# Vision transformer layer: patch embedding, contextual-position attention, mixture-of-experts feed-forward

A Trainium2 kernel in raw Bass, and a series of changes to it. Each change is traced through the code, then its result is given.

The kernel handles 64 images in G = 22 groups of three, so each group has ROWS = 111 token rows, and the last group overlaps the one before it and stores only its final image. Five engine streams run side by side: `sync` loads images and stores results, `gpsimd` regroups patches and computes powers, `tensor` does matmuls and transposes, `scalar` evacuates PSUM and evaluates tanh and exp, and `vector` does the elementwise work. Inside the loops, the first half of group t is interleaved with the feed-forward part of group t - 1. All buffers are fixed, and hand-counted semaphores order the hand-overs, inside the loops with counts that grow with the group index. The result path runs from `ps_acc` through `res2` and `out_sb` to `out`, ordered by `ffn_done`, `res2_done`, `out_ready` and `stored`.

## The inputs

The reference program's inputs, by name, type and shape:

~~~text
x: float32 [64, 3, 96, 96]
L0_tok_W: float32 [256, 768]
L0_tok_b: float32 [256]
L0_tok_cls_token: float32 [1, 1, 256]
L0_tok_pos_embed: float32 [1, 37, 256]
L0_attn_Wq: float32 [256, 1024]
L0_attn_Wkv: float32 [256, 2048]
L0_attn_Wout: float32 [1024, 256]
L0_attn_b_out: float32 [256]
L0_attn_pos_emb: float32 [64, 64]
L0_ffn_router_w: float32 [256, 8]
L0_ffn_gate_w: float32 [8, 256, 256]
L0_ffn_up_w: float32 [8, 256, 256]
L0_ffn_down_w: float32 [8, 256, 256]
L0_ffn_shared_gate_w: float32 [256, 512]
L0_ffn_shared_up_w: float32 [256, 512]
L0_ffn_shared_down_w: float32 [512, 256]
~~~

## The kernel

This version passes the check below.

~~~python
from contextlib import ExitStack
import concourse.bass as bass
from concourse import mybir
ALU = mybir.AluOpType
ACT = mybir.ActivationFunctionType
F32 = mybir.dt.float32
I16 = mybir.dt.int16
U32 = mybir.dt.uint32
AX_X = mybir.AxisListType.X
def vit_tower(nc, x, tok_w, tok_b, cls_token, pos_embed, wq, wkv, wout, b_out, cope_emb,
              router_w, gate_w, up_w, down_w, sh_gate_w, sh_up_w, sh_down_w, out):
    P = 128
    IMGS, CH, SIDE, _ = x.shape
    EMB, PD = tok_w.shape
    TOK = pos_embed.shape[1]
    PATCH = 16
    NPH = SIDE // PATCH
    KE = EMB // P
    KP = PD // P
    INNER = wq.shape[1]
    DH = cope_emb.shape[0]
    HEADS = INNER // DH
    FT = INNER // P
    NEXP, _, FF = gate_w.shape
    SH = sh_gate_w.shape[1] // FF
    NFF = SH + NEXP
    TPG = 3
    ROWS = TPG * TOK
    G = -(-IMGS // TPG)
    XR = TPG * CH * NPH
    NPAT = TPG * NPH * NPH
    SL = TOK + 2
    HB = HEADS // 2
    SCALE = float(DH) ** -0.5
    RNE = 12582912.0
    EPS = 1e-5
    SHIFTS = [32, 16, 8, 4, 2]
    assert TOK + 1 < 64 and FF == 256 and EMB == 256 and ROWS <= P
    with ExitStack() as ctx:
        def sb(name, shape, dt=F32):
            return ctx.enter_context(nc.sbuf_tensor(name, shape, dt))
        def sem(name):
            return ctx.enter_context(nc.semaphore(name))
        tokT = sb("tokT", [P, KP, EMB])
        wq_sb = sb("wq_sb", [P, KE, INNER])
        wkv_sb = sb("wkv_sb", [P, KE, 2 * INNER])
        wout_sb = sb("wout_sb", [P, FT, EMB])
        gu_sb = sb("gu_sb", [P, NEXP, KE, 2, FF])
        down_sb = sb("down_sb", [P, NEXP, KE, EMB])
        sgu_sb = sb("sgu_sb", [P, SH, KE, 2, FF])
        sdown_sb = sb("sdown_sb", [P, SH * KE, EMB])
        rw_sb = sb("rw_sb", [P, KE, NEXP])
        bout_b = sb("bout_b", [P, EMB])
        pe_nat = sb("pe_nat", [TOK + 2, EMB])
        posT = sb("posT", [P, KE, TOK + 2])
        cope_nat = sb("cope_nat", [P, DH])
        ident = sb("ident", [P, P])
        same_img = sb("same_img", [P, TPG, TOK])
        cope_bd = sb("cope_bd", [P, 2, SL])
        posb = sb("posb", [P, KE, TOK])
        scan_keep = sb("scan_keep", [P, HEADS, SL])
        iota8 = sb("iota8", [P, NEXP])
        neg_half = sb("neg_half", [P, 1])
        x_sb = sb("x_sb", [XR, PATCH * SIDE])
        xp_sb = sb("xp_sb", [XR, NPH, PATCH * PATCH])
        patT = sb("patT", [P, 2, NPH, XR])
        hT = sb("hT", [P, KE, TPG, TOK])
        htok = sb("htok", [P, EMB])
        qD = sb("qD", [P, FT, TPG, ROWS])
        qT = sb("qT", [P, FT, TPG, TOK])
        kBD = sb("kBD", [P, FT, TPG, 2, TOK])
        v_sb = sb("v_sb", [P, INNER])
        th = sb("th", [P, HEADS, TOK])
        simS = sb("simS", [P, HEADS, TOK])
        gate = sb("gate", [P, HEADS, SL])
        u = sb("u", [P, HEADS, SL])
        rr = sb("rr", [P, HEADS, SL])
        dI = sb("dI", [P, HEADS, SL], I16)
        dE = sb("dE", [P, HEADS, SL], I16)
        bit = sb("bit", [P, len(SHIFTS), HEADS, SL], I16)
        q = rr
        qpos = sb("qpos", [P, HEADS, TOK], I16)
        nb = sb("nb", [P, HEADS, TOK])
        lg = sb("lg", [P, HEADS, TOK])
        attn = sb("attn", [P, HEADS, TPG, TOK])
        mx = sb("mx", [P, HEADS])
        w_nat = attn[:].rearrange("p h b j -> p (h b j)")[:, :KE * PD].rearrange("p (t d) -> p t d", t=KE)
        den = sb("den", [P, HEADS])
        rden = sb("rden", [P, HEADS])
        attnT = sb("attnT", [P, HEADS, ROWS])
        up = attnT[:].rearrange("p h r -> p (h r)")[:, :HEADS * SL].rearrange("p (h a) -> p h a", a=SL)
        o_sb = sb("o_sb", [P, INNER])
        oT = sb("oT", [P, FT, ROWS])
        res1 = sb("res1", [P, EMB])
        h1 = sb("h1", [P, EMB])
        h1T = sb("h1T", [P, KE, ROWS])
        st1 = sb("st1", [P, 6])
        mv1 = sb("mv1", [P, 2])
        ve1 = sb("ve1", [P, 1])
        rs1 = sb("rs1", [P, 1])
        st2 = sb("st2", [P, 6])
        mv2 = sb("mv2", [P, 2])
        ve2 = sb("ve2", [P, 1])
        rs2 = sb("rs2", [P, 1])
        rmax = sb("rmax", [P, 1])
        rlg = sb("rlg", [P, NEXP])
        rexp = sb("rexp", [P, NEXP])
        rsum = sb("rsum", [P, 1])
        rinv = sb("rinv", [P, 1])
        rsc = sb("rsc", [P, NEXP])
        top = sb("top", [P, 8])
        topi = sb("topi", [P, 8], U32)
        topf = sb("topf", [P, 8])
        c1 = sb("c1", [P, NEXP])
        c2 = sb("c2", [P, NEXP])
        comb = sb("comb", [P, NEXP])
        thg = sb("thg", [P, 2, FF])
        sg = sb("sg", [P, 2, FF])
        hid = sb("hid", [P, 2, FF])
        hidT = sb("hidT", [P, 2, KE, ROWS])
        res2 = sb("res2", [P, EMB])
        out_sb = sb("out_sb", [P, EMB])
        ps_g = ctx.enter_context(nc.psum_tensor("ps_g", [P, 2, 512], F32))
        ps_t = ctx.enter_context(nc.psum_tensor("ps_t", [P, 2, 512], F32))
        ps_e = ctx.enter_context(nc.psum_tensor("ps_e", [P, 2, 512], F32))
        ps_s = ctx.enter_context(nc.psum_tensor("ps_s", [P, 512], F32))
        ps_acc = ctx.enter_context(nc.psum_tensor("ps_acc", [P, 512], F32))
        w_tok = sem("w_tok")
        w_q = sem("w_q")
        w_kv = sem("w_kv")
        w_o = sem("w_o")
        w_ffn = sem("w_ffn")
        w_small = sem("w_small")
        zeroed = sem("zeroed")
        consts = sem("consts")
        setup_t = sem("setup_t")
        setup_sb = sem("setup_sb")
        tables = sem("tables")
        x_in = sem("x_in")
        xp_ready = sem("xp_ready")
        qT_ready = sem("qT_ready")
        xt_done = sem("xt_done")
        xt_sb = sem("xt_sb")
        emb_done = sem("emb_done")
        hT_ready = sem("hT_ready")
        qk_done = sem("qk_done")
        qk_sb = sem("qk_sb")
        sim_done = sem("sim_done")
        tanh_sb = sem("tanh_sb")
        sim_sb = sem("sim_sb")
        cope_done = sem("cope_done")
        v_done = sem("v_done")
        v_ready = sem("v_ready")
        ht_done = sem("ht_done")
        ht_sb = sem("ht_sb")
        htok_ready = sem("htok_ready")
        logits = sem("logits")
        attn_ready = sem("attn_ready")
        at_done = sem("at_done")
        at_sb = sem("at_sb")
        o_done = sem("o_done")
        o_ready = sem("o_ready")
        ot_done = sem("ot_done")
        ot_sb = sem("ot_sb")
        proj_done = sem("proj_done")
        res1_done = sem("res1_done")
        var1 = sem("var1")
        rstd1 = sem("rstd1")
        h1_ready = sem("h1_ready")
        h1t_done = sem("h1t_done")
        h1t_sb = sem("h1t_sb")
        rout_done = sem("rout_done")
        rlg_ready = sem("rlg_ready")
        rexp_ready = sem("rexp_ready")
        gu_done = sem("gu_done")
        thg_ready = sem("thg_ready")
        hid_ready = sem("hid_ready")
        hidt_done = sem("hidt_done")
        hidt_sb = sem("hidt_sb")
        ffn_done = sem("ffn_done")
        res2_done = sem("res2_done")
        var2 = sem("var2")
        rstd2 = sem("rstd2")
        out_ready = sem("out_ready")
        stored = sem("stored")
        dve_attn = sem("dve_attn")
        dve_ffn = sem("dve_ffn")
        DVE_ATTN = 26
        DVE_FFN = 21
        def first(g):
            return isinstance(g, int) and g == 0
        x_rows = x.rearrange("b c (r i) w -> (b c r) (i w)", i=PATCH)
        out_rows = out.rearrange("b t e -> (b t) e")
        def apart(eng):
            eng.nop(nofuse=True)
        def diagonal(ap):
            dims = list(ap.ap)
            step, n = dims[-2]
            return bass.AP(ap.tensor, ap.offset, dims[:-2] + [[step + TOK, n], [dims[-1][0], TOK]])
        block = ctx.enter_context(nc.Block())
        @block.sync
        def _(sp):
            def load_x(g, row):
                if not first(g):
                    sp.wait_ge(xp_ready, g)
                sp.dma_start(x_sb[:, :], x_rows[bass.ds(row, XR), :]).then_inc(x_in, 16)
            def store(g, row, lo, hi):
                sp.wait_ge(out_ready, g + 1)
                n = (hi - lo) // 16 * 16
                sp.dma_start(out_rows[bass.ds(row, n), :], out_sb[lo:lo + n, :]).then_inc(stored, 16)
                sp.dma_start(out_rows[bass.ds(row + n, hi - lo - n), :], out_sb[lo + n:hi, :]).then_inc(stored, 16)
            sp.dma_start(w_nat[:, :, :], tok_w.rearrange("(t p) d -> p t d", p=P)).then_inc(w_tok, 16)
            load_x(0, 0)
            sp.dma_start(pe_nat[:TOK, :], pos_embed[0]).then_inc(w_small, 16)
            sp.dma_start(pe_nat[TOK:TOK + 1, :], tok_b.rearrange("(a e) -> a e", a=1)).then_inc(w_small, 16)
            sp.dma_start(pe_nat[TOK + 1:, :], cls_token[0]).then_inc(w_small, 16)
            for h in range(2):
                sp.dma_start(cope_nat[DH * h:DH * h + DH, :], cope_emb).then_inc(w_small, 16)
            sp.dma_start(wq_sb[:, :, :], wq.rearrange("(t p) n -> p t n", p=P)).then_inc(w_q, 16)
            sp.dma_start(wkv_sb[:, :, :], wkv.rearrange("(t p) n -> p t n", p=P)).then_inc(w_kv, 16)
            sp.dma_start(wout_sb[:, :, :], wout.rearrange("(t p) n -> p t n", p=P)).then_inc(w_o, 16)
            sp.dma_start(bout_b[:, :], b_out.partition_broadcast(P)).then_inc(w_o, 16)
            sp.dma_start(rw_sb[:, :, :], router_w.rearrange("(t p) e -> p t e", p=P)).then_inc(w_ffn, 16)
            for t in range(KE):
                rows = slice(P * t, P * t + P)
                for j, w in enumerate((sh_gate_w, sh_up_w)):
                    sp.dma_start(sgu_sb[:, :, t, j, :], w[rows, :].rearrange("p (s f) -> p s f", f=FF)
                                 ).then_inc(w_ffn, 16)
                for j, w in enumerate((gate_w, up_w)):
                    sp.dma_start(gu_sb[:, :, t, j, :], w[:, rows, :].rearrange("e p f -> p e f")
                                 ).then_inc(w_ffn, 16)
                sp.dma_start(down_sb[:, :, t, :], down_w[:, rows, :].rearrange("e p n -> p e n")
                             ).then_inc(w_ffn, 16)
            sp.dma_start(sdown_sb[:, :, :], sh_down_w.rearrange("(t p) n -> p t n", p=P)).then_inc(w_ffn, 16)
            load_x(1, XR)
            with sp.Fori(2, G - 1) as t:
                load_x(t, t * XR)
                store(t - 2, (t - 2) * ROWS, 0, ROWS)
            load_x(G - 1, (IMGS - TPG) * CH * NPH)
            store(G - 3, (G - 3) * ROWS, 0, ROWS)
            store(G - 2, (G - 2) * ROWS, 0, ROWS)
            done = (G - 1) * TPG
            store(G - 1, done * TOK, (done - IMGS + TPG) * TOK, ROWS)
            sp.wait_ge(stored, 32 * G + 1)
        N_W_FFN = 16 * (2 + 5 * KE)
        @block.gpsimd
        def _(pool):
            for buf in (qD, kBD, cope_bd, gate):
                nc.gpsimd.memset(buf[:], 0.0).then_inc(zeroed, 1)
            nc.gpsimd.memset(scan_keep[:], 1.0).then_inc(consts, 1)
            nc.gpsimd.memset(ident[:], 1.0).then_inc(consts, 1)
            nc.gpsimd.memset(same_img[:], 1.0).then_inc(consts, 1)
            nc.gpsimd.memset(neg_half[:], -0.5).then_inc(consts, 1)
            nc.gpsimd.iota(iota8[:], pattern=[[1, NEXP]], base=0, channel_multiplier=0,
                           allow_small_or_imprecise_dtypes=True).then_inc(consts, 1)
            pool.wait_ge(consts, 5)
            nc.gpsimd.affine_select(out=ident[:], in_=ident[:], compare_op=ALU.is_equal, fill=0.0, base=0,
                                    pattern=[[-1, P]], channel_multiplier=1).then_inc(consts, 1)
            nc.gpsimd.affine_select(out=same_img[:], in_=same_img[:], compare_op=ALU.is_ge, fill=0.0, base=0,
                                    pattern=[[-TOK, TPG], [0, TOK]], channel_multiplier=1).then_inc(consts, 1)
            nc.gpsimd.memset(scan_keep[:, :, SL - 1:SL], 0.0).then_inc(consts, 1)
            pool.wait_ge(consts, 8)
            nc.gpsimd.affine_select(out=same_img[:], in_=same_img[:], compare_op=ALU.is_ge, fill=0.0,
                                    base=TOK - 1, pattern=[[TOK, TPG], [0, TOK]],
                                    channel_multiplier=-1).then_inc(consts, 1)
            def regroup(g):
                pool.wait_ge(x_in, g * 16 + 16)
                if not first(g):
                    pool.wait_ge(xt_done, g * 2)
                apart(pool)
                nc.gpsimd.tensor_copy(xp_sb[:, :, :].rearrange("p r (i w) -> p r i w", w=PATCH),
                                      x_sb[:, :].rearrange("p (i r w) -> p r i w", r=NPH, w=PATCH)
                                      ).then_inc(xp_ready, 1)
            def stage1(g):
                for s in range(2):
                    pool.wait_ge(qk_sb, g * 4 + s + 1)
                    apart(pool)
                    for f in range(4 * s, 4 * s + 4):
                        ins = nc.gpsimd.tensor_copy(qT[:, f], diagonal(qD[:, f]))
                    ins.then_inc(qT_ready, 1)
                pool.wait_ge(ht_sb, g + 1)
                if first(g):
                    pool.wait_ge(w_o, 32)
                nc.gpsimd.tensor_tensor(htok[:ROWS], htok[:ROWS], bout_b[:ROWS], ALU.add).then_inc(htok_ready, 1)
            def norm(g, var, ve, rs, rstd):
                pool.wait_ge(var, g + 1)
                nc.gpsimd.tensor_tensor(rs[:ROWS], ve[:ROWS], neg_half[:ROWS], ALU.pow).then_inc(rstd, 1)
            regroup(0)
            stage1(0)
            regroup(1)
            norm(0, var1, ve1, rs1, rstd1)
            with pool.Fori(1, G - 1) as t:
                stage1(t)
                regroup(t + 1)
                norm(t - 1, var2, ve2, rs2, rstd2)
                norm(t, var1, ve1, rs1, rstd1)
            stage1(G - 1)
            norm(G - 2, var2, ve2, rs2, rstd2)
            norm(G - 1, var1, ve1, rs1, rstd1)
            norm(G - 1, var2, ve2, rs2, rstd2)
        @block.tensor
        def _(pe):
            def stage1(g):
                pe.wait_ge(xp_ready, g + 1)
                apart(pe)
                for half in range(2):
                    for c in range(NPH):
                        mm = nc.tensor.transpose(ps_g[:, half, c * XR:(c + 1) * XR],
                                                 xp_sb[:, c, P * half:P * half + P], ident[:XR, :XR])
                    mm.then_inc(xt_done, 1)
                pe.wait_ge(xt_sb, g * 2 + 2)
                pt = patT[:, :, :, :].rearrange("p h c (b k r) -> p h c b k r", b=TPG, k=CH)
                for m in range(KE):
                    for k in range(KP):
                        mm = nc.tensor.matmul(ps_t[:, 0, m * NPAT:(m + 1) * NPAT], tokT[:, k, m * P:(m + 1) * P],
                                              pt[:, k % 2, :, :, k // 2, :], start=(k == 0), stop=(k == KP - 1))
                mm.then_inc(emb_done, 1)
                pe.wait_ge(hT_ready, (g + 1) * KE)
                if first(g):
                    pe.wait_ge(w_q, 16)
                    pe.wait_ge(w_kv, 16)
                banks = [ps_t[:, 1], ps_g[:, 0], ps_g[:, 1], ps_t[:, 0]]
                for s, bank in enumerate(banks):
                    w = wq_sb if s < 2 else wkv_sb
                    for f in range(4):
                        c = (4 * (s % 2) + f) * P
                        for k in range(KE):
                            mm = nc.tensor.matmul(bank[:, f * ROWS:(f + 1) * ROWS], w[:, k, c:c + P],
                                                  hT[:, k], start=(k == 0), stop=(k == KE - 1))
                    mm.then_inc(qk_done, 1)
                pe.wait_ge(qk_sb, g * 4 + 4)
                for s, bank in enumerate([ps_t[:, 1], ps_g[:, 0]]):
                    for f in range(4):
                        for b in range(TPG):
                            mm = nc.tensor.matmul(bank[:ROWS, f * 2 * TOK:(f + 1) * 2 * TOK],
                                                  qD[:, 4 * s + f, b], kBD[:, 4 * s + f, b],
                                                  start=(b == 0), stop=(b == TPG - 1))
                    mm.then_inc(sim_done, 1)
                for s, bank in enumerate([ps_g[:, 1], ps_t[:, 0]]):
                    for k in range(KE):
                        mm = nc.tensor.matmul(bank[:ROWS], hT[:, k],
                                              wkv_sb[:, k, INNER + 512 * s:INNER + 512 * s + 512],
                                              start=(k == 0), stop=(k == KE - 1))
                    mm.then_inc(v_done, 1)
                pe.wait_ge(sim_sb, g * 2 + 1)
                for k in range(KE):
                    mm = nc.tensor.transpose(ps_t[:ROWS, 1, k * P:(k + 1) * P],
                                             hT[:, k].rearrange("p b t -> p (b t)"), ident[:])
                mm.then_inc(ht_done, 1)
                pe.wait_ge(qT_ready, g * 2 + 2)
                for f in range(FT):
                    c = f % 4 * 2 * SL
                    mm = nc.tensor.matmul(ps_e[:ROWS, f // 4, c:c + 2 * SL], qT[:, f], cope_bd[:, :, :],
                                          start=True, stop=True)
                mm.then_inc(cope_done, 1)
            def stage2(g):
                pe.wait_ge(attn_ready, g + 1)
                for s in range(4):
                    bank = (ps_g[:, s] if s < 2 else ps_t[:, s - 2])
                    for i in range(4):
                        mm = nc.tensor.transpose(bank[:ROWS, i * ROWS:(i + 1) * ROWS], attn[:ROWS, 4 * s + i],
                                                 ident[:ROWS, :ROWS])
                    mm.then_inc(at_done, 1)
                pe.wait_ge(v_ready, g * 2 + 2)
                for h in range(HEADS):
                    if h % 4 == 0:
                        pe.wait_ge(at_sb, g * 4 + h // 4 + 1)
                    mm = nc.tensor.matmul(ps_e[:ROWS, h // HB, h % HB * DH:h % HB * DH + DH], attnT[:ROWS, h],
                                          v_sb[:ROWS, h * DH:h * DH + DH], start=True, stop=True)
                    if h % HB == HB - 1:
                        mm.then_inc(o_done, 1)
                for s in range(2):
                    pe.wait_ge(o_ready, g * 2 + s + 1)
                    for f in range(4):
                        c = (4 * s + f) * P
                        mm = nc.tensor.transpose(ps_g[:, s, f * ROWS:(f + 1) * ROWS], o_sb[:ROWS, c:c + P],
                                                 ident[:ROWS, :ROWS])
                    mm.then_inc(ot_done, 1)
                if first(g):
                    pe.wait_ge(w_o, 32)
                for f in range(FT):
                    if f % 4 == 0:
                        pe.wait_ge(ot_sb, g * 2 + f // 4 + 1)
                    mm = nc.tensor.matmul(ps_s[:ROWS, :EMB], oT[:, f], wout_sb[:, f, :],
                                          start=(f == 0), stop=(f == FT - 1))
                mm.then_inc(proj_done, 1)
            def ffn(f, after):
                pe.wait_ge(h1_ready, f + 1)
                if after is not None:
                    pe.wait_ge(sim_sb, after * 2 + 2)
                for k in range(KE):
                    mm = nc.tensor.transpose(ps_g[:, 0, k * ROWS:(k + 1) * ROWS], h1[:ROWS, k * P:(k + 1) * P],
                                             ident[:ROWS, :ROWS])
                mm.then_inc(h1t_done, 1)
                pe.wait_ge(h1t_sb, f + 1)
                for k in range(KE):
                    mm = nc.tensor.matmul(ps_s[:ROWS, :NEXP], h1T[:, k], rw_sb[:, k, :],
                                          start=(k == 0), stop=(k == KE - 1))
                mm.then_inc(rout_done, 1)
                if after is not None:
                    pe.wait_ge(v_ready, after * 2 + 2)
                    pe.wait_ge(ht_sb, after + 1)
                pe.wait_ge(res2_done, f + 1)
                def gate_up(i):
                    w = sgu_sb[:, i] if i < SH else gu_sb[:, i - SH]
                    for k in range(KE):
                        mm = nc.tensor.matmul(ps_g[:ROWS, (i + 1) % 2], h1T[:, k], w[:, k],
                                              start=(k == 0), stop=(k == KE - 1))
                    mm.then_inc(gu_done, 1)
                gate_up(0)
                gate_up(1)
                for i in range(NFF):
                    pe.wait_ge(hid_ready, f * NFF + i + 1)
                    for k in range(KE):
                        mm = nc.tensor.transpose(ps_t[:, i % 2, k * ROWS:(k + 1) * ROWS],
                                                 hid[:ROWS, i % 2, k * P:(k + 1) * P], ident[:ROWS, :ROWS])
                    mm.then_inc(hidt_done, 1)
                    if i + 2 < NFF:
                        gate_up(i + 2)
                    pe.wait_ge(hidt_sb, f * NFF + i + 1)
                    for k in range(KE):
                        w = sdown_sb[:, i * KE + k] if i < SH else down_sb[:, i - SH, k]
                        mm = nc.tensor.matmul(ps_acc[:ROWS, :EMB], hidT[:, i % 2, k], w,
                                              start=(i == 0 and k == 0), stop=(i == NFF - 1 and k == KE - 1))
                mm.then_inc(ffn_done, 1)
            pe.wait_ge(w_tok, 16)
            pe.wait_ge(consts, 9)
            for s, bank in enumerate([ps_g[:, 0], ps_g[:, 1], ps_t[:, 0]]):
                for j in range(2):
                    for m in range(KE):
                        mm = nc.tensor.transpose(bank[:, j * EMB + m * P:j * EMB + m * P + P],
                                                 w_nat[:, m, (2 * s + j) * P:(2 * s + j + 1) * P], ident[:])
                mm.then_inc(setup_t, 1)
            pe.wait_ge(w_small, 80)
            for m in range(KE):
                mm = nc.tensor.transpose(ps_t[:, 1, m * (TOK + 2):(m + 1) * (TOK + 2)],
                                         pe_nat[:, m * P:(m + 1) * P], ident[:TOK + 2, :TOK + 2])
            mm.then_inc(setup_t, 1)
            pe.wait_ge(setup_sb, 3)
            pe.wait_ge(tables, 7)
            pe.wait_ge(zeroed, 4)
            stage1(0)
            stage2(0)
            pe.wait_ge(w_ffn, N_W_FFN)
            with pe.Fori(1, G) as t:
                stage1(t)
                ffn(t - 1, t)
                stage2(t)
            ffn(G - 1, None)
        @block.scalar
        def _(act):
            def stage1(g):
                for half in range(2):
                    act.wait_ge(xt_done, g * 2 + half + 1)
                    nc.scalar.copy(patT[:, half], ps_g[:, half, :NPH * XR].rearrange("p (c n) -> p c n", n=XR)
                                   ).then_inc(xt_sb, 1)
                banks = [ps_t[:, 1], ps_g[:, 0], ps_g[:, 1], ps_t[:, 0]]
                for s, bank in enumerate(banks):
                    act.wait_ge(qk_done, g * 4 + s + 1)
                    src = bank[:, :4 * ROWS].rearrange("p (f b t) -> p f b t", f=4, b=TPG)
                    if s < 2:
                        nc.scalar.copy(diagonal(qD[:, 4 * s:4 * s + 4]), src).then_inc(qk_sb, 1)
                    else:
                        dst = kBD[:, 4 * (s - 2):4 * (s - 2) + 4]
                        nc.scalar.copy(dst[:DH, :, :, 0], src[:DH])
                        nc.scalar.copy(dst[DH:, :, :, 1], src[DH:]).then_inc(qk_sb, 1)
                for s, bank in enumerate([ps_t[:, 1], ps_g[:, 0]]):
                    act.wait_ge(sim_done, g * 2 + s + 1)
                    src = bank[:ROWS, :HB * TOK].rearrange("p (h j) -> p h j", j=TOK)
                    nc.scalar.activation(th[:ROWS, HB * s:HB * s + HB], src, ACT.Tanh, scale=0.5 * SCALE
                                         ).then_inc(tanh_sb, 1)
                    nc.scalar.mul(simS[:ROWS, HB * s:HB * s + HB], src, SCALE).then_inc(sim_sb, 1)
                for s, bank in enumerate([ps_g[:, 1], ps_t[:, 0]]):
                    act.wait_ge(v_done, g * 2 + s + 1)
                    nc.scalar.copy(v_sb[:ROWS, 512 * s:512 * s + 512], bank[:ROWS]).then_inc(v_ready, 1)
                act.wait_ge(ht_done, g + 1)
                if not first(g):
                    act.wait_ge(res1_done, g)
                nc.scalar.copy(htok[:ROWS], ps_t[:ROWS, 1, :EMB]).then_inc(ht_sb, 1)
            def stage2(g):
                for s in range(2):
                    act.wait_ge(ot_done, g * 2 + s + 1)
                    nc.scalar.copy(oT[:, 4 * s:4 * s + 4],
                                   ps_g[:, s, :4 * ROWS].rearrange("p (f r) -> p f r", f=4)).then_inc(ot_sb, 1)
            def softmax_exp(g):
                act.wait_ge(logits, g + 1)
                nc.scalar.activation(attn[:ROWS], lg[:ROWS].unsqueeze(2).to_broadcast([ROWS, HEADS, TPG, TOK]),
                                     ACT.Exp).then_inc(attn_ready, 1)
            def ffn(f, g):
                act.wait_ge(h1t_done, f + 1)
                nc.scalar.copy(h1T[:], ps_g[:, 0, :KE * ROWS].rearrange("p (k r) -> p k r", k=KE)
                               ).then_inc(h1t_sb, 1)
                def gate_tanh(i):
                    act.wait_ge(gu_done, f * NFF + i + 1)
                    nc.scalar.activation(thg[:ROWS, i % 2], ps_g[:ROWS, (i + 1) % 2, :FF], ACT.Tanh, scale=0.5
                                         ).then_inc(thg_ready, 1)
                gate_tanh(0)
                act.wait_ge(rlg_ready, f + 1)
                nc.scalar.activation(rexp[:ROWS], rlg[:ROWS], ACT.Exp, accum_out=rsum[:ROWS]
                                     ).then_inc(rexp_ready, 1)
                gate_tanh(1)
                for i in range(NFF):
                    act.wait_ge(hidt_done, f * NFF + i + 1)
                    nc.scalar.copy(hidT[:, i % 2], ps_t[:, i % 2, :KE * ROWS].rearrange("p (k r) -> p k r", k=KE)
                                   ).then_inc(hidt_sb, 1)
                    if i + 2 < NFF:
                        gate_tanh(i + 2)
                    if i == NFF - 1 and g is not None:
                        softmax_exp(g)
            act.wait_ge(setup_t, 3)
            for s, bank in enumerate([ps_g[:, 0], ps_g[:, 1], ps_t[:, 0]]):
                nc.scalar.copy(tokT[:, 2 * s:2 * s + 2], bank.rearrange("p (j e) -> p j e", j=2)
                               ).then_inc(setup_sb, 1)
            act.wait_ge(zeroed, 4)
            stage1(0)
            softmax_exp(0)
            stage2(0)
            with act.Fori(1, G) as t:
                stage1(t)
                ffn(t - 1, t)
                stage2(t)
            ffn(G - 1, None)
        @block.vector
        def _(dve):
            class Steps:
                def __init__(self, sem, per):
                    self.sem, self.per, self.n = sem, per, 0
                def did(self, ins):
                    ins.then_inc(self.sem, 1)
                    self.n += 1
                def settle(self, g):
                    dve.wait_ge(self.sem, g * self.per + self.n)
                def end(self):
                    assert self.n == self.per, (self.n, self.per)
                    self.n = 0
            A = Steps(dve_attn, DVE_ATTN)
            F = Steps(dve_ffn, DVE_FFN)
            V = nc.vector
            def embed(g):
                dve.wait_ge(emb_done, g + 1)
                for m in range(KE):
                    src = ps_t[:, 0, m * NPAT:(m + 1) * NPAT].rearrange("p (c b r) -> p c b r", c=NPH, b=TPG)
                    dst = hT[:, m, :, 1:].rearrange("p b (r c) -> p c b r", c=NPH)
                    pos = posb[:, m, 1:].rearrange("p (r c) -> p c r", c=NPH).unsqueeze(2).to_broadcast(
                        [P, NPH, TPG, NPH])
                    V.tensor_tensor(dst, src, pos, ALU.add).then_inc(hT_ready, 1)
            table = ps_e[:ROWS, :, :HB * SL].rearrange("p s (h a) -> p s h a", a=SL)
            def split(t, a0, a1):
                return t[:ROWS, :, a0:a1].rearrange("p (s h) a -> p s h a", s=2)
            def flat(t):
                return t[:ROWS].rearrange("p h a -> p (h a)")
            def cope(g, part):
                if part == 0:
                    dve.wait_ge(tanh_sb, g * 2 + 2)
                    A.did(V.tensor_scalar(gate[:ROWS, :, 1:1 + TOK], th[:ROWS], -0.5, 0.5, ALU.mult, ALU.add))
                if part == 1:
                    A.settle(g)
                    A.did(V.tensor_tensor_scan(flat(u)[:, ::-1], flat(scan_keep)[:, ::-1], flat(gate)[:, ::-1],
                                               0.0, ALU.mult, ALU.add))
                if part == 2:
                    A.settle(g)
                    A.did(V.tensor_scalar(flat(rr), flat(u), RNE, -RNE, ALU.add, ALU.add))
                    A.settle(g)
                    A.did(V.tensor_tensor(flat(up), flat(u), flat(rr), ALU.is_gt))
                    A.settle(g)
                    A.did(V.tensor_tensor(flat(dI), flat(rr), flat(up), ALU.add))
                if part == 3:
                    A.settle(g)
                    A.did(V.tensor_scalar(flat(dE), flat(dI), 62, None, ALU.bitwise_and))
                    for n, d in enumerate(SHIFTS):
                        ins = V.tensor_scalar(bit[:ROWS, n].rearrange("p h a -> p (h a)"), flat(dI), d, None,
                                              ALU.bitwise_and)
                    A.did(ins)
                    A.settle(g)
                    A.did(V.tensor_tensor(flat(q), flat(u), flat(dE), ALU.subtract))
                if part == 4:
                    dve.wait_ge(cope_done, g + 1)
                    for n, d in enumerate(SHIFTS):
                        A.settle(g)
                        apart(dve)
                        A.did(V.copy_predicated(table[:, :, :, 0:SL - d], split(bit[:, n], 0, SL - d),
                                                table[:, :, :, d:SL]))
                if part == 5:
                    A.settle(g)
                    A.did(V.tensor_scalar(qpos[:ROWS], q[:ROWS, :, 1:1 + TOK], 0.0, None, ALU.is_gt))
                    A.did(V.tensor_copy(split(nb, 0, TOK), table[:, :, :, 0:TOK]))
                    A.settle(g)
                    apart(dve)
                    A.did(V.copy_predicated(split(nb, 0, TOK), split(qpos, 0, TOK), table[:, :, :, 2:2 + TOK]))
                    A.did(V.tensor_scalar(flat(q).bitcast(U32), flat(q).bitcast(U32), 0x7FFFFFFF, None,
                                          ALU.bitwise_and))
                if part == 6:
                    centre = table[:, :, :, 1:1 + TOK]
                    A.settle(g)
                    A.did(V.tensor_tensor(split(nb, 0, TOK), split(nb, 0, TOK), centre, ALU.subtract))
                    A.settle(g)
                    A.did(V.tensor_tensor(nb[:ROWS], q[:ROWS, :, 1:1 + TOK], nb[:ROWS], ALU.mult))
                    A.settle(g)
                    A.did(V.tensor_tensor(split(nb, 0, TOK), split(nb, 0, TOK), centre, ALU.add))
                if part == 7:
                    dve.wait_ge(sim_sb, g * 2 + 2)
                    A.settle(g)
                    A.did(V.tensor_tensor(nb[:ROWS], nb[:ROWS], simS[:ROWS], ALU.add))
                    A.settle(g)
                    A.did(V.tensor_reduce(mx[:ROWS], nb[:ROWS], AX_X, ALU.max))
                    A.settle(g)
                    V.tensor_tensor(lg[:ROWS], nb[:ROWS], mx[:ROWS].unsqueeze(2).to_broadcast([ROWS, HEADS, TOK]),
                                    ALU.subtract).then_inc(logits, 1)
            def attention(g):
                dve.wait_ge(attn_ready, g + 1)
                A.did(V.tensor_reduce(den[:ROWS], attn[:ROWS, :, 0], AX_X, ALU.add))
                A.settle(g)
                A.did(V.reciprocal(rden[:ROWS], den[:ROWS]))
                keep = same_img[:ROWS].rearrange("p b j -> p (b j)").unsqueeze(1).to_broadcast([ROWS, 4, ROWS])
                for s in range(4):
                    bank = (ps_g[:, s] if s < 2 else ps_t[:, s - 2])
                    dve.wait_ge(at_done, g * 4 + s + 1)
                    V.tensor_tensor(attnT[:ROWS, 4 * s:4 * s + 4],
                                    bank[:ROWS, :4 * ROWS].rearrange("p (h r) -> p h r", h=4), keep, ALU.mult
                                    ).then_inc(at_sb, 1)
                A.settle(g)
                for s in range(2):
                    dve.wait_ge(o_done, g * 2 + s + 1)
                    scale = rden[:ROWS, HB * s:HB * s + HB].unsqueeze(2).to_broadcast([ROWS, HB, DH])
                    V.tensor_tensor(o_sb[:ROWS, 512 * s:512 * s + 512].rearrange("p (h d) -> p h d", d=DH),
                                    ps_e[:ROWS, s].rearrange("p (h d) -> p h d", d=DH), scale, ALU.mult
                                    ).then_inc(o_ready, 1)
            def norm1(g):
                dve.wait_ge(proj_done, g + 1)
                dve.wait_ge(htok_ready, g + 1)
                V.tensor_tensor(res1[:ROWS], ps_s[:ROWS, :EMB], htok[:ROWS], ALU.add).then_inc(res1_done, 1)
                dve.wait_ge(res1_done, g + 1)
                A.did(V.bn_stats(st1[:ROWS], res1[:ROWS]))
                A.settle(g)
                apart(dve)
                A.did(V.bn_aggr(mv1[:ROWS], st1[:ROWS]))
                A.settle(g)
                V.tensor_scalar(ve1[:ROWS], mv1[:ROWS, 1:2], EPS, None, ALU.add).then_inc(var1, 1)
                dve.wait_ge(rstd1, g + 1)
                V.tensor_scalar(h1[:ROWS], res1[:ROWS], mv1[:ROWS, 0:1], rs1[:ROWS], ALU.subtract, ALU.mult
                                ).then_inc(h1_ready, 1)
                A.end()
            def router(f, part):
                if part == 0:
                    dve.wait_ge(rout_done, f + 1)
                    F.did(V.tensor_reduce(rmax[:ROWS], ps_s[:ROWS, :NEXP], AX_X, ALU.max))
                    F.settle(f)
                    V.tensor_scalar(rlg[:ROWS], ps_s[:ROWS, :NEXP], rmax[:ROWS], None, ALU.subtract
                                    ).then_inc(rlg_ready, 1)
                if part == 1:
                    dve.wait_ge(rexp_ready, f + 1)
                    F.did(V.reciprocal(rinv[:ROWS], rsum[:ROWS]))
                    F.settle(f)
                    F.did(V.tensor_scalar(rsc[:ROWS], rexp[:ROWS], rinv[:ROWS], 0.5, ALU.mult, ALU.mult))
                    F.settle(f)
                    apart(dve)
                    F.did(V.max(top[:ROWS], rsc[:ROWS]))
                    F.settle(f)
                    apart(dve)
                    F.did(V.max_index(topi[:ROWS], top[:ROWS], rsc[:ROWS]))
                    F.settle(f)
                    F.did(V.tensor_copy(topf[:ROWS], topi[:ROWS]))
                    F.settle(f)
                    F.did(V.tensor_scalar(c1[:ROWS], iota8[:ROWS], topf[:ROWS, 0:1], top[:ROWS, 0:1],
                                          ALU.is_equal, ALU.mult))
                    F.did(V.tensor_scalar(c2[:ROWS], iota8[:ROWS], topf[:ROWS, 1:2], top[:ROWS, 1:2],
                                          ALU.is_equal, ALU.mult))
                    F.settle(f)
                    F.did(V.tensor_tensor(comb[:ROWS], c1[:ROWS], c2[:ROWS], ALU.add))
                    F.settle(f)
            def hidden(f, i):
                bank = ps_g[:ROWS, (i + 1) % 2]
                dve.wait_ge(thg_ready, f * NFF + i + 1)
                F.did(V.scalar_tensor_tensor(sg[:ROWS, i % 2], thg[:ROWS, i % 2], 1.0, bank[:, :FF],
                                             ALU.add, ALU.mult))
                F.settle(f)
                weight = 0.5 if i < SH else comb[:ROWS, i - SH:i - SH + 1]
                V.scalar_tensor_tensor(hid[:ROWS, i % 2], sg[:ROWS, i % 2], weight, bank[:, FF:],
                                       ALU.mult, ALU.mult).then_inc(hid_ready, 1)
            def norm2(f):
                dve.wait_ge(ffn_done, f + 1)
                V.tensor_tensor(res2[:ROWS], ps_acc[:ROWS, :EMB], h1[:ROWS], ALU.add).then_inc(res2_done, 1)
                dve.wait_ge(res2_done, f + 2)
                F.did(V.bn_stats(st2[:ROWS], res2[:ROWS]))
                F.settle(f)
                apart(dve)
                F.did(V.bn_aggr(mv2[:ROWS], st2[:ROWS]))
                F.settle(f)
                V.tensor_scalar(ve2[:ROWS], mv2[:ROWS, 1:2], EPS, None, ALU.add).then_inc(var2, 1)
                dve.wait_ge(rstd2, f + 1)
                dve.wait_ge(stored, 32 * f + 1)
                V.tensor_scalar(out_sb[:ROWS], res2[:ROWS], mv2[:ROWS, 0:1], rs2[:ROWS], ALU.subtract, ALU.mult
                                ).then_inc(out_ready, 1)
                F.end()
            def ffn(f, g):
                router(f, 0)
                hidden(f, 0)
                router(f, 1)
                for i in range(1, NFF):
                    hidden(f, i)
                    if g is not None and i <= 8:
                        cope(g, i - 1)
            dve.wait_ge(setup_t, 4)
            dve.wait_ge(zeroed, 4)
            V.tensor_copy(posT[:], ps_t[:, 1, :KE * (TOK + 2)].rearrange("p (m t) -> p m t", m=KE)
                          ).then_inc(tables, 1)
            dve.wait_ge(tables, 1)
            for m in range(KE):
                V.tensor_scalar(posb[:, m, 1:], posT[:, m, 1:TOK], posT[:, m, TOK:TOK + 1], None, ALU.add
                                ).then_inc(tables, 1)
                V.tensor_tensor(hT[:, m, :, 0:1], posT[:, m, 0:1].unsqueeze(1).to_broadcast([P, TPG, 1]),
                                posT[:, m, TOK + 1:].unsqueeze(1).to_broadcast([P, TPG, 1]), ALU.add
                                ).then_inc(tables, 1)
            for h in range(2):
                part = slice(DH * h, DH * h + DH)
                V.tensor_copy(cope_bd[part, h, :], cope_nat[part, SL - 1::-1]).then_inc(tables, 1)
            V.memset(res2[:], 0.0).then_inc(res2_done, 1)
            V.memset(out_sb[:], 0.0).then_inc(stored, 1)
            dve.wait_ge(consts, 9)
            dve.wait_ge(tables, 7)
            embed(0)
            for part in range(8):
                cope(0, part)
            attention(0)
            norm1(0)
            with dve.Fori(1, G) as t:
                embed(t)
                ffn(t - 1, t)
                norm2(t - 1)
                attention(t)
                norm1(t)
            ffn(G - 1, None)
            norm2(G - 1)
_INS = ['x', 'L0_tok_W', 'L0_tok_b', 'L0_tok_cls_token', 'L0_tok_pos_embed', 'L0_attn_Wq', 'L0_attn_Wkv',
        'L0_attn_Wout', 'L0_attn_b_out', 'L0_attn_pos_emb', 'L0_ffn_router_w', 'L0_ffn_gate_w', 'L0_ffn_up_w',
        'L0_ffn_down_w', 'L0_ffn_shared_gate_w', 'L0_ffn_shared_up_w', 'L0_ffn_shared_down_w']
_OUTS = [((64, 37, 256), 'float32')]
def kernel(**inputs):
    import numpy as _np
    import concourse.bacc as _bacc
    from concourse import mybir as _mybir
    from concourse.bass_utils import run_bass_kernel_spmd as _run
    nc = _bacc.Bacc("TRN2", target_bir_lowering=False, num_devices=1)
    arrays, args = {}, []
    for name in _INS:
        a = _np.ascontiguousarray(inputs[name])
        arrays[f"in_{name}_dram"] = a
        args.append(nc.dram_tensor(f"in_{name}_dram", a.shape, _mybir.dt.from_np(a.dtype), kind="ExternalInput").ap())
    for i, (shape, dtype) in enumerate(_OUTS):
        dt = _mybir.dt.from_np(_np.dtype(dtype))
        args.append(nc.dram_tensor(f"out_{i}_dram", shape, dt, kind="ExternalOutput").ap())
    vit_tower(nc, *args)
    r = _run(nc, [arrays], core_ids=[0])
    got = tuple(r.results[0][f"out_{i}_dram"] for i in range(len(_OUTS)))
    return got[0]
~~~

## The check

Each version is built for the chip and then run in the instruction-level simulator with its race detector on. The run must end, and the outputs must be finite and agree with the reference within bounds. A version can fail by a data race (a PSUM bank conflict among them), a semaphore race, a deadlock, NaN or inf, wrong values, a read of memory that it has not written, or a refusal by the build. The simulator fills memory that was never written with NaN and refuses most reads of bytes that still belong to an earlier tile.

## Change 1, to the kernel above

~~~diff
--- before.py
+++ after.py
@@ -241,7 +241,7 @@
             store(G - 2, (G - 2) * ROWS, 0, ROWS)
             done = (G - 1) * TPG
             store(G - 1, done * TOK, (done - IMGS + TPG) * TOK, ROWS)
-            sp.wait_ge(stored, 32 * G + 1)
+            sp.wait_ge(stored, 32 * G)
         N_W_FFN = 16 * (2 + 5 * KE)
         @block.gpsimd
         def _(pool):
@@ -400,7 +400,7 @@
                 if after is not None:
                     pe.wait_ge(v_ready, after * 2 + 2)
                     pe.wait_ge(ht_sb, after + 1)
-                pe.wait_ge(res2_done, f + 1)
+                pe.wait_ge(res2_done, f)
                 def gate_up(i):
                     w = sgu_sb[:, i] if i < SH else gu_sb[:, i - SH]
                     for k in range(KE):
@@ -680,7 +680,7 @@
             def norm2(f):
                 dve.wait_ge(ffn_done, f + 1)
                 V.tensor_tensor(res2[:ROWS], ps_acc[:ROWS, :EMB], h1[:ROWS], ALU.add).then_inc(res2_done, 1)
-                dve.wait_ge(res2_done, f + 2)
+                dve.wait_ge(res2_done, f + 1)
                 F.did(V.bn_stats(st2[:ROWS], res2[:ROWS]))
                 F.settle(f)
                 apart(dve)
@@ -688,7 +688,7 @@
                 F.settle(f)
                 V.tensor_scalar(ve2[:ROWS], mv2[:ROWS, 1:2], EPS, None, ALU.add).then_inc(var2, 1)
                 dve.wait_ge(rstd2, f + 1)
-                dve.wait_ge(stored, 32 * f + 1)
+                dve.wait_ge(stored, 32 * f)
                 V.tensor_scalar(out_sb[:ROWS], res2[:ROWS], mv2[:ROWS, 0:1], rs2[:ROWS], ALU.subtract, ALU.mult
                                 ).then_inc(out_ready, 1)
                 F.end()
@@ -714,8 +714,6 @@
             for h in range(2):
                 part = slice(DH * h, DH * h + DH)
                 V.tensor_copy(cope_bd[part, h, :], cope_nat[part, SL - 1::-1]).then_inc(tables, 1)
-            V.memset(res2[:], 0.0).then_inc(res2_done, 1)
-            V.memset(out_sb[:], 0.0).then_inc(stored, 1)
             dve.wait_ge(consts, 9)
             dve.wait_ge(tables, 7)
             embed(0)
~~~

The change removes the start-up memsets of `res2` and `out_sb` with their increments of `res2_done` and `stored`, and lowers by one every wait on those two semaphores. Two things are to be checked: whether each lowered wait still names the count that its own producer reaches, and whether every element of `res2` and `out_sb` that is read has been written without the memsets.

`res2_done` is now raised by the add into `res2` in `norm2`, by 1 per call, so the add of `norm2(f)` takes it from f to f + 1. The wait before `V.bn_stats` names f + 1 and needs that very add. `pe.wait_ge(res2_done, f)` needs the adds up to `norm2(f - 1)`, which have read `ps_acc` before `ffn(f)` restarts it. `stored` rises by the two DMAs of each `store`, 32 a call. At `32 * f`, `norm2(f)` needs all f earlier stores, and store f is held behind `out_ready` at f + 1, so none of its increments can stand in for an earlier one. The last wait is 704 = 22 × 32, the full total.

`res2` is read as `res2[:ROWS]`, rows 0 to 110, which the add has just written. `store` reads `out_sb` within rows 0 to 110, in its last call rows 74 to 110, after `out_ready` at g + 1. The write to `out_sb[:ROWS]` that gives this count covers those rows, so the memsets supplied no byte that is read.

Verdict: it passes the check.

Result: the version passed the check.

## Change 2, on top of change 1

~~~diff
--- before.py
+++ after.py
@@ -241,7 +241,7 @@
             store(G - 2, (G - 2) * ROWS, 0, ROWS)
             done = (G - 1) * TPG
             store(G - 1, done * TOK, (done - IMGS + TPG) * TOK, ROWS)
-            sp.wait_ge(stored, 32 * G)
+            sp.wait_ge(stored, 32 * G + 1)
         N_W_FFN = 16 * (2 + 5 * KE)
         @block.gpsimd
         def _(pool):
~~~

The change raises the last wait of the `sync` block on `stored` from `32 * G` to `32 * G + 1`. Two things are to be checked: whether the wait on `stored` in `norm2` agrees with the increments of the earlier stores, and whether all increments of `stored` in the program add up to at least the count that the last wait names.

In the version it starts from, `norm2(f)` waits for `stored` at `32 * f` before it writes `out_sb`. Each `store` issues two DMAs that add 16 each, and store f waits for `out_ready` at f + 1, which that write itself gives. For f = 21 the wait is 672, and stores 0 to 20 add 21 × 32 = 672. The count meets the wait exactly, so every `norm2` proceeds and every store is issued.

`sync` calls `store` for t = 2 to 20 in its loop, which covers groups 0 to 18, then for groups 19, 20 and 21. That makes 22 calls and 22 × 32 = 704 increments, starting from 0. The last wait now names `32 * G + 1` = 705. Once both DMAs of the last `store` have landed, `stored` stands at 704, and all its producers lie before the wait in the same queue. One increment is missing and nothing remains to give it. All of `out` has been written, yet the `sync` stream stays parked on its last line and the run does not end.

Verdict: it deadlocks.

Result: the version deadlocked.

~~~text
DeadlockException: Deadlock detected!
simulate(): machine quiescent with 5 timeline(s) still parked — deadlock:
  The program has branches, so an instruction said to be still to come may never run.
  Core 0: SP is stuck at I-1485 (UnconditionalBranch, just after kernel.py:211): stored (Sem157) is 704 and must be >= 705. Everything found on this core that adds to it has run; SP I-121 (DMACopy, kernel.py:211) is the last in program order.
  Core 0: PE is stuck at I-1493 (EventSemaphore, just after kernel.py:423): barrier_Pool_Activation_PE_DVE_SP_release (Sem97) is 0 and must be >= 1. PL I-1500 (EventSemaphore) would add 4, but comes 1 instruction after I-1499, where PL is stuck.
[cut]
~~~

## Change 3, to the kernel above

~~~diff
--- before.py
+++ after.py
@@ -241,7 +241,7 @@
             store(G - 2, (G - 2) * ROWS, 0, ROWS)
             done = (G - 1) * TPG
             store(G - 1, done * TOK, (done - IMGS + TPG) * TOK, ROWS)
-            sp.wait_ge(stored, 32 * G + 1)
+            sp.wait_ge(stored, 32 * G)
         N_W_FFN = 16 * (2 + 5 * KE)
         @block.gpsimd
         def _(pool):
@@ -264,6 +264,7 @@
                                     base=TOK - 1, pattern=[[TOK, TPG], [0, TOK]],
                                     channel_multiplier=-1).then_inc(consts, 1)
             def regroup(g):
+                apart(pool)
                 pool.wait_ge(x_in, g * 16 + 16)
                 if not first(g):
                     pool.wait_ge(xt_done, g * 2)
~~~

The change lowers the last wait of the `sync` block on `stored` from `32 * G + 1` to `32 * G`, and puts an `apart(pool)` at the start of `regroup`. Two things are to be checked: whether `regroup` still reads `x_sb` only after its wait on `x_in`, and whether `stored` at `32 * G` implies that both DMAs of the last `store` have landed.

In `regroup` the new `apart(pool)` issues a `nop`, and `pool.wait_ge(x_in, g * 16 + 16)` still stands in front of the `tensor_copy` that reads `x_sb`. `load_x(g)` adds 16 to `x_in`, and the next load waits for `xp_ready` at g + 1, which that copy gives. One load is in flight at a time, so the count means a full `x_sb`. This place holds.

`stored` gets 1 from `V.memset(out_sb[:], 0.0).then_inc(stored, 1)` and 32 from each of 22 calls of `store`, 705 in all. `norm2(21)` waits for 32 × 21 + 1 = 673 before it lets the last `store` go, so that store starts from 673 and its two DMAs raise the count to 689 and 705 when complete. The lowered wait asks for 704, which is 31 of their 32 increments. The Trainium skill's page "DMA: Bandwidth & Descriptors" says the engines of a DMA finish independently and only the full count means all data landed. The wait can pass part-way through the last store, which is a semaphore race, and `sync` may finish with output bytes in flight.

Verdict: it fails with a semaphore race.

Result: the version failed with a semaphore race.

~~~text
SemaphoreRace: SP (I-1492) waits for semaphore $157 stored >= 704, which can be met part-way through SP (I-120) (incremented it to 689), SP (I-121) (incremented it to 705): on hardware the wait may pass before all of it has landed.
~~~

## Change 4, to the kernel above

~~~diff
--- before.py
+++ after.py
@@ -241,7 +241,7 @@
             store(G - 2, (G - 2) * ROWS, 0, ROWS)
             done = (G - 1) * TPG
             store(G - 1, done * TOK, (done - IMGS + TPG) * TOK, ROWS)
-            sp.wait_ge(stored, 32 * G + 1)
+            sp.wait_ge(stored, 32 * G)
         N_W_FFN = 16 * (2 + 5 * KE)
         @block.gpsimd
         def _(pool):
~~~

The change lowers the last wait of the `sync` block on `stored` from `32 * G + 1` to `32 * G`. Two things are to be checked: whether `stored` at `32 * G` implies that every DMA into `out` has landed, given all the increments of that semaphore, and whether the wait in `norm2` at `32 * f + 1` keeps `out_sb` unchanged until the earlier stores have read it.

`stored` has two kinds of producer: the start-up memset of `out_sb`, which adds 1, and the two DMAs of each `store`, which add 16 each. `store(21)` is released by `norm2(21)`, which has waited for 32 × 21 + 1 = 673. From there one DMA reads 32 rows of `out_sb`, 74 to 105, and the other reads the 5 rows 106 to 110. Both have landed at 673 + 32 = 705. The last wait asks for `32 * G` = 704, so 31 of these 32 increments suffice. By the Trainium skill's page "DMA: Bandwidth & Descriptors", each engine's increment vouches for that engine's data alone. One share of the last store can still be on its way to `out` when the wait passes. The memset's 1 fills the gap, and the wait is a semaphore race that can also bite on a chip.

In `norm2` the wait names `32 * f + 1`, the memset's 1 plus all of f earlier stores. Store f waits for `out_ready` at f + 1, given by the write behind this wait, so the count is exact and `out_sb` is kept. The fault lies in the last wait alone.

Verdict: it fails with a semaphore race.

Result: the version failed with a semaphore race.

~~~text
SemaphoreRace: SP (I-1489) waits for semaphore $157 stored >= 704, which can be met part-way through SP (I-120) (incremented it to 689), SP (I-121) (incremented it to 705): on hardware the wait may pass before all of it has landed.
~~~
